# A change to a kernel

A Trainium2 kernel in raw Bass. Each change is traced through the code before it is run; then its result is given, and at the end why.

## The inputs

From the reference program:

~~~python
kernel_name = 'mk_gnn_preln_d1_gnn_r32_a22cc9'
_drawn_inputs = setup_inputs
def setup_inputs(seed: int=0):
    np.random.seed(seed)
    _w = jnp.asarray
    def _rec_inputs():
        import jax
        import jax.numpy as jnp
        _gk = jax.random.key(seed)
        x = -0.000202 + 1 * jax.random.normal(jax.random.fold_in(_gk, 1), (50000, 128), jnp.float32)
        src = jax.random.randint(jax.random.fold_in(_gk, 2), (25000,), 0, 50000, jnp.int32)
        dst = jnp.minimum((50000 * jax.random.uniform(jax.random.fold_in(_gk, 3), (25000,)) ** 2.0).astype(jnp.int32), 49999)
        _o = jnp.argsort(dst, stable=True)
        src = src[_o]
        dst = dst[_o]
        edge_weight = jax.random.uniform(jax.random.fold_in(_gk, 12), (25000,), jnp.float32, 0.0, 0.999998)
        return (x, src, dst, edge_weight)
    x, src, dst, edge_weight = _rec_inputs()
    def _L0_gnn_setup():
        import jax, jax.numpy as jnp
        import numpy as np
        N, E, H = (50000, 25000, 128)
        LN_EPS = 1e-05
        def layer_norm(x, gamma, beta):
            mu = jnp.mean(x, axis=-1, keepdims=True)
            var = jnp.mean((x - mu) ** 2, axis=-1, keepdims=True)
            return (x - mu) * jax.lax.rsqrt(var + LN_EPS) * gamma + beta
        key = jax.random.key(seed)
        ks = jax.random.split(key, 8)
        sc = 1.0 / np.sqrt(2 * H)
        return {'x': jax.random.normal(ks[0], (N, H), dtype=jnp.float32), 'edge_index': jax.random.randint(ks[1], (2, E), 0, N, dtype=jnp.int64), 'edge_weights': jax.random.uniform(ks[2], (E,), dtype=jnp.float32), 'msg_w': jax.random.normal(ks[3], (2 * H, H), dtype=jnp.float32) * sc, 'msg_b': jnp.zeros((H,), jnp.float32), 'msg_g': jnp.ones((H,), jnp.float32), 'msg_beta': jnp.zeros((H,), jnp.float32), 'upd_w': jax.random.normal(ks[4], (2 * H, H), dtype=jnp.float32) * sc, 'upd_b': jnp.zeros((H,), jnp.float32), 'upd_g': jnp.ones((H,), jnp.float32), 'upd_beta': jnp.zeros((H,), jnp.float32), 'gate_w': jax.random.normal(ks[5], (H, 1), dtype=jnp.float32) / np.sqrt(H), 'gate_b': jnp.zeros((1,), jnp.float32)}
    _L0_gnn_all = _L0_gnn_setup()
    _L0_gnn_in = {k: v for k, v in _L0_gnn_all.items() if k in ('msg_w', 'msg_b', 'msg_g', 'msg_beta', 'upd_w', 'upd_b', 'upd_g', 'upd_beta', 'gate_w', 'gate_b')}
    del _L0_gnn_all
    return {'x': x, 'src': src, 'dst': dst, 'edge_weight': edge_weight, 'L0_gnn_msg_w': _L0_gnn_in['msg_w'], 'L0_gnn_msg_b': _L0_gnn_in['msg_b'], 'L0_gnn_msg_g': _L0_gnn_in['msg_g'], 'L0_gnn_msg_beta': _L0_gnn_in['msg_beta'], 'L0_gnn_upd_w': _L0_gnn_in['upd_w'], 'L0_gnn_upd_b': _L0_gnn_in['upd_b'], 'L0_gnn_upd_g': _L0_gnn_in['upd_g'], 'L0_gnn_upd_beta': _L0_gnn_in['upd_beta'], 'L0_gnn_gate_w': _L0_gnn_in['gate_w'], 'L0_gnn_gate_b': _L0_gnn_in['gate_b']}
def setup_inputs(seed=0):
    import zlib
    import numpy as np
    out = dict(_drawn_inputs(seed))
    spreads = {'L0_gnn_msg_b': (0.0, 0.659),
     'L0_gnn_msg_g': (1.0, 0.6),
     'L0_gnn_msg_beta': (0.0, 0.8),
     'L0_gnn_upd_b': (0.0, 0.1),
     'L0_gnn_upd_g': (1.0, 0.2),
     'L0_gnn_upd_beta': (0.0, 0.276)}
    factors = {}
    for name, (base, spread) in spreads.items():
        noise = np.random.default_rng([zlib.crc32(name.encode()), seed]).standard_normal(out[name].shape)
        drawn = base * np.exp(spread * noise) if base else spread * noise
        out[name] = jnp.asarray(drawn.astype(out[name].dtype))
    for name, factor in factors.items():
        out[name] = (out[name] * factor).astype(out[name].dtype)
    return out
~~~

## The kernel

This version passes the check below. Parts that the changes do not touch are left out, as marked.

~~~python
from contextlib import ExitStack
import concourse.bass as bass
from concourse import mybir
N, E, H = 50000, 25000, 128
P = 128
G = 4
NG = -(-N // (P * G))
LAST_BASE = N - P * G
LAST_IN_PM = max(g for g in range(NG) if g % 4 == 2)
J = 196
EG = J // G
EPAD = P * J
FULL = E // J
REST = E - FULL * J
WIDE = 112
RING = 32
EARLY = 5
AHEAD = 8
REFILLED = 36
EPS = 1e-5
ROOT = float(H) ** 0.5
BIAS = 3 * H + 1
FAR = float(1 << 20)
TINY = 1e-30
NO_NODE = 1 << 17
EUN = 8
XS = 8
BORDERS1, VIOLATIONS, FLAG, BORDERS2, MATRICES, WEIGHTS, INDICES = 3, 7, 8, 10, 14, 26, 36
f32, bf16, i32 = mybir.dt.float32, mybir.dt.bfloat16, mybir.dt.int32
u32, u8 = mybir.dt.uint32, mybir.dt.uint8
ALU, ACT, AX = mybir.AluOpType, mybir.ActivationFunctionType, mybir.AxisListType
class Group:
    def __init__(self, at, turn=None, un=0, bases=None):
        self.at, self.turn, self.un, self.bases = at, turn, un, bases
    def back(self, k):
        return Group(self.at - k, self.turn, self.un, self.bases)
    def times(self, c, d=0):
        return c * self.at + d if self.turn is None else self.turn * (c * self.un) + (c * self.at + d)
    def rounds(self, c, d=0, ring=4):
        a = c * (self.at // ring) + d
        return a if self.turn is None else self.turn * (c * self.un // ring) + a
class Steps:
    def __init__(self, sem, per):
        self.sem, self.per, self.eng, self.g, self.n = sem, per, None, None, 0
    def begin(self, eng, g):
        self.eng, self.g, self.n = eng, g, 0
    def mark(self, ins):
        self.n += 1
        assert self.n <= self.per
        ins.then_inc(self.sem, 1)
    def wait(self):
        self.eng.wait_ge(self.sem, self.g.times(self.per, self.n))
    def after(self, eng, g, n=None):
        eng.wait_ge(self.sem, g.times(self.per, self.per if n is None else n))
def run_steps(eng, step, n_groups, skew, lead, un, first=0, beside=None):
    turns = (n_groups - 1 - lead) // un
    stop = lead + turns * un
    for s in range(first, lead):
        step(Group(s))
    with eng.Fori(0, turns) as i:
        bases = {}
        for u in range(un):
            step(Group(lead + u, i, un, bases))
    for s in range(stop, n_groups + skew):
        step(Group(s))
        if beside is not None and s >= n_groups:
            beside(Group(s - n_groups))
def live(g, n_groups):
    return g.turn is not None or 0 <= g.at < n_groups
def beyond(g, n):
    return g.turn is not None or g.at >= n
def build(nc, x, src, dst, edge_weight, msg_w, msg_b, msg_g, msg_beta, upd_w, upd_b, upd_g, upd_beta,
          gate_w, gate_b, out):
    ctx = ExitStack()
    nc.disable_value_cache = True
    with ctx:
        def sb(name, shape, dt=f32):
            return ctx.enter_context(nc.sbuf_tensor(name, shape, dt))
        def sem(name):
            return ctx.enter_context(nc.semaphore(name))
        def sem4(name):
            return [sem(f"{name}{i}") for i in range(4)]
        sums_dram = nc.dram_tensor("running_sums", (EPAD, H), f32).ap()
        sorted_dram = nc.dram_tensor("sorted_edges", (EPAD, 4), i32).ap()
# ... lines 85 to 88 left out
        ht_src = work[:, 8 * G * H:10 * G * H].rearrange("p (a f) -> p a f", a=2)
        t_buf = work[:, 10 * G * H:14 * G * H].rearrange("p (a k h) -> p a k h", a=4, h=H)
        dev_t = work[0:G + 1, 12 * G * H + 2 * H:13 * G * H].rearrange("p (a h) -> p a h", a=2)
        shifts = work[0:G + 1, 13 * G * H:14 * G * H]
        hrow = sb("hrow", [P, 4, G, H])
        acc = sb("acc", [P, 4, G, H])
        at_ = sb("at", [P, 2, G * H])
        xload = sb("xload", [P, XS, G, H])
        junk = sb("junk", [P, 2, G, H], bf16)
        w_all = sb("w_all", [P, 4, H])
# ... lines 99 to 123 left out
        rs = sb("rs", [P, 4, 16])
# ... lines 125 to 137 left out
        grs = sb("grs", [P, 4, G])
# ... lines 139 to 150 left out
        def pre(i, n=J):
            return prep[:, i * (J + 4):i * (J + 4) + n]
# ... lines 153 to 160 left out
        TAIL_SLOT = EG - RING
# ... lines 162 to 170 left out
        pt = ctx.enter_context(nc.psum_tensor("pt", [P, 2, G * H], f32))
        pm = ctx.enter_context(nc.psum_tensor("pm", [P, G, H], f32))
        pa = ctx.enter_context(nc.psum_tensor("pa", [P, G * H], f32))
        py = ctx.enter_context(nc.psum_tensor("py", [P, 2, G, 2 * H], f32))
# ... lines 175 to 195 left out
        s_x = [sem(f"x_loaded{i}") for i in range(XS)]
# ... lines 197 to 202 left out
        def stages(kind, names):
            return {n: Steps(sem(f"{kind}_{n}"), per) for n, per in names.items()}
# ... lines 205 to 219 left out
        nd = stages("node", {"stats": 2, "nb": 1, "gain": 3, "mix": 1, "ln": 1, "rstd": 1, "h": 1, "ht": 1, "post": 1,
                             "flip": 1, "upd": 1, "final": 1,
                             "grs": 1,
                             "devt": 1,
                             "dev": 1,
                             "shift": 1,
# ... lines 226 to 239 left out
        def rows4(v):
            return v.rearrange("p (k h) -> p k h", h=H)
        def slot(g, part, base=None, n=G):
            if g.turn is None:
                a = (g.at % RING) * 2 * G * H + part * G * H
                return rows4(ring[:, a:a + n * H])
            return rows4(ring[:, bass.ds(base + (g.at % EUN * 2 + part) * G * H, n * H)])
        def slot_base(eng, g):
            if g.turn is None:
                return None
            b = g.at // EUN
            if b not in g.bases:
                g.bases[b] = eng.snap(((g.turn + b) % (RING // EUN)) * (EUN * 2 * G * H))
            return g.bases[b]
        def one_mark(L, eng, g, ins):
            L.begin(eng, g)
            L.mark(ins)
        def row_stats(L, g, rows, at):
            for m in range(rows.shape[1]):
                last = nc.vector.bn_stats(st[:, g.at % 4, at + m, :], rows[:, m, :])
            return last
        def aggregate(L, g, n):
            for m in range(n):
                last = nc.vector.bn_aggr(mv[:, (g.at + 1) % 4, m, :], st[:, g.at % 4, m, :])
            L.mark(last)
        def moment(L, g, n, which):
            s4 = (g.at + 1) % 4
            v = st[:, g.at % 4, 0:n, :]
            if which == 0:
                nc.vector.tensor_tensor(mv[:, s4, 0:n, 0], v[:, :, 1], v[:, :, 4], ALU.add)
                nc.vector.tensor_tensor(s_dif[:, 0:n], v[:, :, 1], v[:, :, 4], ALU.subtract)
                L.mark(nc.vector.tensor_tensor(s_var[:, 0:n], v[:, :, 2], v[:, :, 5], ALU.add))
            elif which == 1:
                L.mark(nc.vector.tensor_tensor(s_dif[:, 0:n], s_dif[:, 0:n], s_dif[:, 0:n], ALU.mult))
            else:
                L.mark(nc.vector.scalar_tensor_tensor(mv[:, s4, 0:n, 1], s_dif[:, 0:n], H / 4, s_var[:, 0:n],
                                                      ALU.mult, ALU.add))
        def logs(act, d, s, k, scale=1.0):
            one_mark(d["ln"], act, s, nc.scalar.activation(lnv[:, s.at % 4, 0:k], mv[:, s.at % 4, 0:k, 1], ACT.Ln,
                                                           bias=eps_col[:, :], scale=scale))
        def rstds(act, d, s, k):
            act.wait_ge(d["ln"].sem, s.times(1, 1))
            if d is nd:
                nc.scalar.activation(dev[:, s.at % 4, :], lnv[:, s.at % 4, G:2 * G], ACT.Exp, scale=0.5)
            one_mark(d["rstd"], act, s, nc.scalar.activation(rs[:, s.at % 4, 0:k], lnv[:, s.at % 4, 0:k], ACT.Exp,
                                                             scale=-0.5))
        def minus_mean(dve, d, g, n, factor=-1.0):
            d["rstd"].after(dve, g.back(-1))
            s4 = (g.at + 1) % 4
            one_mark(d["nb"], dve, g, nc.vector.scalar_tensor_tensor(
                nb[:, s4, 0:n], mv[:, s4, 0:n, 0], factor, rs[:, s4, 0:n], ALU.mult, ALU.mult))
        def h_rows(g, dest, rows, at):
            s4 = (g.at + 1) % 4
            for m in range(rows.shape[1]):
                last = nc.scalar.activation(dest[:, m, :], rows[:, m, :], ACT.Relu, bias=nb[:, s4, at + m:at + m + 1],
                                            scale=rs[:, s4, at + m:at + m + 1])
            return last
        def squares(prod, slot, at, n=G, j=0, scale=1.0 / ROOT, width=H, k0=0):
            for k in range(n):
                last = nc.scalar.activation(junk[:, j, k0 + k, 0:width], prod[:, k, 0:width], ACT.Square, scale=scale,
                                            accum_out=mv[:, slot, at + k, 1:2])
            return last
        def post(act, g, slot, at):
            ed["upd"].after(act, g)
            squares(py[:, g.at % 2], slot, at, G, 0, 1.0)
            one_mark(ed["post"], act, g, nc.scalar.activation(ge[:, g.at % 2, :], py[:, g.at % 2, :, H], ACT.Exp,
                                                              scale=-1.0))
        def node_post(act, g, slot, first):
            q = node_q[g.at % 2]
            if first == 0:
                nd["upd"].after(act, g)
            squares(q[:, first:first + 2], slot, G + first, 2, 0, width=H - 1, k0=first)
            if first:
                one_mark(nd["post"], act, g, nc.scalar.activation(ge[:, g.at % 2, :], q[:, :, H - 1], ACT.Exp, scale=-1.0))
        def dev_row(act, g):
            nd["devt"].after(act, g)
            if beyond(g, 2):
                nd["shift"].after(act, g.back(2))
            one_mark(nd["dev"], act, g, nc.scalar.activation(dev_t[0:G, g.at % 2, :], node_d[0:G, 0, :], ACT.Copy))
        def gates(act, g, which):
            L, b = ed["gate"], g.at % 4
            if which == 0:
                ed["post"].after(act, g)
                L.begin(act, g)
                L.mark(nc.scalar.activation(e1[:, b, :], ge[:, g.at % 2, :], ACT.Ln, bias=1.0))
            else:
                L.wait()
                L.mark(nc.scalar.activation(gt[:, b, :], e1[:, b, :], ACT.Exp, scale=-1.0))
        def gated_relu(act, d, g, n=G, first=0, done=True):
            if first == 0:
                d["beta"].after(act, g)
            for k in range(first, n):
                last = nc.scalar.activation(t_buf[:, g.at % 4, k, :], t_buf[:, g.at % 4, k, :], ACT.Relu,
                                            scale=gt[:, g.at % 4, k:k + 1])
            if done:
                one_mark(d["relu"], act, g, last)
        def gain(dve, d, g, which, n=G):
            L, b = d["gain"], g.at % 4
            if which == 0:
                d["post"].after(dve, g)
                L.begin(dve, g)
                L.mark(nc.vector.tensor_scalar(e1[:, b, 0:n], ge[:, g.at % 2, 0:n], 1.0, None, ALU.add))
            elif which == 1:
                L.wait()
                L.mark(nc.vector.reciprocal(gt[:, b, 0:n], e1[:, b, 0:n]))
            else:
                L.wait()
                L.mark(nc.vector.tensor_scalar(omg[:, b, 0:n], gt[:, b, 0:n], -1.0, 1.0, ALU.mult, ALU.add))
        def scaled_gate(dve, g, slot):
            one_mark(nd["grs"], dve, g, nc.vector.tensor_tensor(grs[:, g.at % 4, :], gt[:, g.at % 4, :],
                                                                rs[:, slot, G:2 * G], ALU.mult))
        def rectified(dve, g):
            nd["shift"].after(dve, g)
            nd["grs"].after(dve, g)
            one_mark(nd["t"], dve, g, nc.vector.scalar_tensor_tensor(
                t_buf[:, g.at % 2], node_u[g.at % 4], 0.0, grs[:, g.at % 4, :].unsqueeze(2).to_broadcast([P, G, H]),
                ALU.max, ALU.mult))
        def mix_row(g, k, h, xr, dest):
            return nc.vector.scalar_tensor_tensor(dest[:, k, :], h[:, k, :], omg[:, g.at % 4, k:k + 1], xr[:, k, :],
                                                  ALU.mult, ALU.add)
        def over_rows(v, n=G):
            return v[:, :].unsqueeze(1).to_broadcast([P, n, H])
        def by_std(t, prod, slot, at, row, op=ALU.mult, n=G, before_last=None):
            for k in range(n):
                if k == n - 1 and before_last is not None:
                    before_last()
                last = nc.vector.scalar_tensor_tensor(t[:, k, :], prod[:, k, 0:H], rs[:, slot, at + k:at + k + 1],
                                                      row[:, :], ALU.mult, op)
            return last
        def beta(dve, d, g, t, by, n=G):
            d["gamma"].after(dve, g)
            one_mark(d["beta"], dve, g, nc.vector.tensor_tensor(t, t, over_rows(by, n), ALU.add))
        def final(dve, d, g, dest, term, ready):
            d["mix"].after(dve, g)
            d[ready].after(dve, g)
            one_mark(d["final"], dve, g, nc.vector.tensor_tensor(dest, dest, term, ALU.add))
        block = ctx.enter_context(nc.Block())
        @block.sync
        def _(sp):
# ... lines 379 to 384 left out
            def base(g):
                return LAST_BASE if g.turn is None and g.at == NG - 1 else g.times(P * G)
            def rows(t, g):
                b = base(g)
                v = t[b:b + P * G, :] if g.turn is None else t[bass.ds(b, P * G), :]
                return v.rearrange("(p k) h -> p k h", k=G)
            def node_step(s):
                if live(s, NG):
                    if beyond(s, XS):
                        nd["mix"].after(sp, s.back(XS))
                    sp.dma_start(xload[:, s.at % XS], rows(x, s)).then_inc(s_x[s.at % XS], 16)
                g = s.back(XS)
                if live(g, NG):
                    nd["final"].after(sp, g)
                    if g.turn is None and g.at == NG - 1:
                        q = g.back(1)
                        sp.wait_ge(s_st[q.at % 4], q.rounds(16, 16))
                    sp.dma_start(rows(out, g), o[:, g.at % 4]).then_inc(s_st[g.at % 4], 16)
            for g in range(XS):
# ... lines 404 to 408 left out
            sums_v = sums_dram.rearrange("(p j) h -> p j h", j=J)
            def edge_step(g):
                ed["sum"].after(sp, g)
                c = g.times(G)
                v = sums_v[:, c:c + G, :] if g.turn is None else sums_v[:, bass.ds(c, G), :]
                sp.dma_start(v, acc[:, g.at % 4]).then_inc(s_sums[g.at % 4], 16)
# ... lines 415 to 421 left out
        def _(pool):
# ... lines 423 to 455 left out
            def gather(dest, rows, idx, s):
                pool.indirect_dma_start(out=dest, out_offset=None, in_=rows,
                                        in_offset=bass.IndirectOffsetOnAxis(ap=idx, axis=0),
                                        **(if_tail if rows is x else {})).then_inc(s, 16)
            def scatter(rows, idx, s):
                pool.indirect_dma_start(out=out, out_offset=bass.IndirectOffsetOnAxis(ap=idx, axis=0),
                                        in_=rows, in_offset=None, **if_tail).then_inc(s, 16)
            def gather_src(g, k):
                if k == 0 and g >= 4:
                    pool.wait_ge(s_gsrc[g % 4], G * 16 * (g // 4))
                c = g * G + k
                gather(slot(Group(g), 0)[:, k, :], x, src_i[:, c:c + 1], s_gsrc[g % 4])
            def gather_dst(g, k):
                if k == 0 and g >= 4:
                    pool.wait_ge(s_gdst[g % 4], G * 16 * (g // 4))
                c = g * G + k
                gather(slot(Group(g), 1)[:, k, :], x, gidx[:, c:c + 1], s_gdst[g % 4])
            pool.wait_ge(s_prep, BORDERS2)
            for g in range(EARLY):
# ... lines 475 to 480 left out
            for g in range(NG):
# ... lines 482 to 484 left out
                done = upto
                nd["mix"].after(pool, Group(g))
            for g in range(AHEAD):
                ed["h"].after(pool, Group(g), 1)
                for k in range(G):
                    gather_src(g + RING, k)
# ... lines 491 to 495 left out
            for g in range(EG):
                if g == EG - 2:
                    for i in range(4):
                        pool.wait_ge(s_sums[i], 16 * len(range(i, EG, 4)))
                    gather(tail_f, sums_dram, tidx[:, 2:3], s_tf)
                pool.wait_ge(ed["final"].sem, g + 1)
                for k in range(G):
                    c = g * G + k
# ... lines 504 to 508 left out
                if g == TAIL_SLOT:
                    gather(tail_x, x, tidx[:, 0:1], s_tx)
            pool.wait_ge(tl["final"].sem, 1)
            scatter(tail_o, tidx[:, 1:2], s_to)
            pool.wait_ge(s_to, 16)
        @block.vector
        def _(dve):
            prep_n = [0]
            def link(ins):
                prep_n[0] += 1
                ins.then_inc(s_prep, 1)
                dve.wait_ge(s_prep, prep_n[0])
            nc.vector.memset(src_i[:, :], 0)
            nc.vector.memset(dst_i[:, :], NO_NODE)
            nc.vector.memset(w_f[:, :], 0.0).then_inc(s_memset, 1)
            nc.vector.memset(shifts[:, :], 0.0).then_inc(s_zero, 1)
            nc.vector.memset(cont[:, :], 0.0)
            nc.vector.memset(mv[:, :, :, :], 1.0)
            link(nc.vector.memset(ones_j, 1.0))
            dve.wait_ge(s_dst, 3 * 16)
            dve.wait_ge(s_const, 2)
            def node_step(s):
                g = s.back(4)
                fin, new = live(g, NG), live(s, NG)
                if fin:
                    gain(dve, nd, g, 0)
                if new:
                    dve.wait_ge(s_x[s.at % XS], s.rounds(16, 16, XS))
                    L = nd["stats"]
                    row_stats(L, s, xload[:, s.at % XS, 0:1], 0)
                if fin:
                    gain(dve, nd, g, 1)
                if new:
                    row_stats(L, s, xload[:, s.at % XS, 1:2], 1)
                if fin:
                    gain(dve, nd, g, 2)
                if live(s.back(1), NG):
                    minus_mean(dve, nd, s.back(1), G)
                if fin:
                    nd["rstd"].after(dve, s)
                    scaled_gate(dve, g, s.at % 4)
                if new:
                    L.begin(dve, s)
                if fin:
                    if beyond(g, 4):
                        dve.wait_ge(s_st[g.at % 4], g.rounds(16))
                    nd["gain"].after(dve, g)
                for k in range(G):
                    if fin:
                        if new and k == 2:
                            L.mark(ins)
                        if new and k == G - 1:
                            L.wait()
                        last = mix_row(g, k, hrow[:, g.at % 4], xload[:, g.at % XS], o[:, g.at % 4])
                    if new and k < 2:
                        ins = row_stats(L, s, xload[:, s.at % XS, 2 + k:3 + k], 2 + k)
                if fin:
                    one_mark(nd["mix"], dve, g, last)
                elif new:
                    L.mark(ins)
                    L.wait()
                if new:
                    aggregate(L, s, G)
                if live(s.back(5), NG):
                    rectified(dve, s.back(5))
                f = s.back(6)
                if live(f, NG):
                    final(dve, nd, f, o[:, f.at % 4], t_buf[:, f.at % 2], "t")
            def border_columns():
                link(nc.vector.tensor_copy(dst_f, dst_i[:, :]))
                nc.vector.tensor_scalar(dbf, ones[:, :], dst_f[:, 0:1], None, ALU.mult)
                link(nc.vector.tensor_scalar(dbl, ones[:, :], dst_f[:, J - 1:J], None, ALU.mult))
            border_columns()
            assert prep_n[0] == BORDERS1, prep_n
            nc.vector.tensor_tensor(viol[:, 0:J - 1], dst_f[:, 0:J - 1], dst_f[:, 1:J], ALU.is_gt)
            link(nc.vector.memset(viol[:, J - 1:J], 0.0))
            link(nc.vector.reduce_sum(col[:, 0:1], viol, AX.X))
            dve.wait_ge(s_prep_pe, 1)
            link(nc.vector.scalar_tensor_tensor(scr, pm[:, 0, :], dst_f[:, J - 1:J], below[:, :],
                                                ALU.is_lt, ALU.mult, accum_out=col[:, 1:2]))
# ... lines 589 to 595 left out
            with dve.If(unordered > 0):
                fall = [0]
                def flink(ins, n=None):
                    fall[0] += 1
                    ins.then_inc(s_fall, 1)
                    dve.wait_ge(s_fall, fall[0] if n is None else n)
                nc.vector.memset(keys[:, E:EPAD], float(NO_NODE))
                nc.vector.memset(rec[:, :], 0)
# ... lines 604 to 727 left out
            def edge_step(s):
# ... lines 729 to 739 left out
                if new:
                    dve.wait_ge(s_gsrc[s.at % 4], s.rounds(G * 16, G * 16))
                    at = slot_base(dve, s)
                    L = ed["stats"]
                    row_stats(L, s, slot(s, 0, at), 0)
                if live(s.back(1), EG):
                    minus_mean(dve, ed, s.back(1), 2 * G, -0.5)
                f = s.back(9)
                if live(f, EG):
                    final(dve, ed, f, o[:, f.at % 4], t_buf[:, f.at % 4], "relu")
                q = s.back(3)
                if live(q, EG):
                    if beyond(q, 4):
                        dve.wait_ge(s_sums[q.at % 4], q.rounds(16))
                    ed["rstd"].after(dve, s)
                    one_mark(ed["gamma_m"], dve, q, by_std(acc[:, q.at % 4], pm, s.at % 4, 2 * G, be_msg, ALU.add))
                if fin:
                    if beyond(g, 4):
                        dve.wait_ge(s_scat[g.at % 4], g.rounds(16 * G))
                    else:
                        dve.wait_ge(s_st[g.at], 16 * len(range(g.at, NG, 4)))
                    ed["rstd"].after(dve, s)
                    one_mark(ed["gamma"], dve, g, by_std(t_buf[:, g.at % 4], py[:, g.at % 2], s.at % 4, 3 * G, g_upd))
                    beta(dve, ed, g, t_buf[:, g.at % 4], be_upd)
                if new:
                    L.begin(dve, s)
                    dve.wait_ge(s_gdst[s.at % 4], s.rounds(G * 16, G * 16))
                    L.mark(row_stats(L, s, slot(s, 1, at), G))
                if live(q, EG):
                    weights = cw[:, q.at % 4, G:2 * G]
                    ed["cw"].after(dve, q)
                    ed["gamma_m"].after(dve, q)
                    one_mark(ed["msgw"], dve, q, nc.vector.scalar_tensor_tensor(
                        acc[:, q.at % 4], acc[:, q.at % 4], 0.0, weights.unsqueeze(2).to_broadcast([P, G, H]),
                        ALU.max, ALU.mult))
                if fin:
                    ed["rest"].after(dve, g)
                    fat = slot_base(dve, g)
                if summing:
                    ed["msgw"].after(dve, m)
                    before = acc[:, (m.at - 1) % 4, G - 1, :]
                    S = ed["sum"]
                    S.begin(dve, m)
                for k in range(G):
                    if summing:
                        if k:
                            S.wait()
                        S.mark(nc.vector.scalar_tensor_tensor(acc[:, m.at % 4, k, :], before, cw[:, m.at % 4, k:k + 1],
                                                              acc[:, m.at % 4, k, :], ALU.mult, ALU.add))
                        before = acc[:, m.at % 4, k, :]
                    if fin:
                        last = mix_row(g, k, h_dst[:, (g.at + NG) % XS], slot(g, 1, fat), o[:, g.at % 4])
                    if new and k in (0, 2):
                        L.wait()
                        moment(L, s, 2 * G, k // 2)
                if fin:
                    one_mark(ed["mix"], dve, g, last)
                if new:
                    L.wait()
                    moment(L, s, 2 * G, 2)
            run_steps(dve, node_step, NG, 6, 9, 8, first=4, beside=edge_step)
            z = Group(0)
            tx, th = tail_x.unsqueeze(1), tail_h.unsqueeze(1)
            def tail_step(s):
                L = tl["stats"]
                if s.at == 1:
                    dve.wait_ge(s_tx, 16)
                    L.begin(dve, z)
                    L.mark(nc.vector.bn_stats(tail_st[:, :], tail_x))
                elif s.at == 2:
                    L.wait()
                    L.mark(nc.vector.bn_aggr(tail_mv[:, 0, :], tail_st[:, :]))
                elif s.at == 4:
                    tl["rstd"].after(dve, z)
                    one_mark(tl["nb"], dve, z, nc.vector.scalar_tensor_tensor(
                        tail_nb[:, :], tail_mv[:, 0, 0:1], -1.0, tail_rs[:, 0:1], ALU.mult, ALU.mult))
            run_steps(dve, edge_step, EG, 9, 2 * EUN, EUN, first=6, beside=tail_step)
            tl["msg"].after(dve, z)
            dve.wait_ge(s_tf, 16)
            one_mark(tl["sum"], dve, z, nc.vector.tensor_tensor(tail_a, pm[:, 0, :], tail_f, ALU.add))
            for k in range(3):
                gain(dve, tl, z, k, 1)
            tl["gain"].after(dve, z)
            one_mark(tl["mix"], dve, z, mix_row(z, 0, th, tx, tail_o.unsqueeze(1)))
            ed["final"].after(dve, Group(EG - 1))
            dve.wait_ge(tl["rstd"].sem, 2)
            one_mark(tl["gamma"], dve, z, nc.vector.scalar_tensor_tensor(
                t_buf[:, 0, 0, :], py[:, 0, 0, 0:H], tail_rs[:, 1:2], g_upd[:, :], ALU.mult, ALU.mult))
            beta(dve, tl, z, t_buf[:, 0, 0:1], be_upd, 1)
            final(dve, tl, z, tail_o.unsqueeze(1), t_buf[:, 0, 0:1], "relu")
        @block.scalar
        def _(act):
# ... lines 832 to 841 left out
            act.wait_ge(s_zero, 1)
            for k in range(G):
                act.dma_start(shifts[k:k + 1, k * H:(k + 1) * H], upd_beta.rearrange("(a h) -> a h", a=1)
                              ).then_inc(s_w, 16)
            nc.scalar.preload_act_table_set("natural_log_exp_and_others")
            act.wait_ge(s_prep, BORDERS1)
            def evacuate(d, g, dest, source, func, stage, flip):
                d[flip].after(act, g)
                one_mark(d[stage], act, g, nc.scalar.activation(dest, source, func))
            def node_step(s):
                if live(s.back(1), NG):
                    nd["stats"].after(act, s.back(1))
                if live(s.back(4), NG):
                    nd["post"].after(act, s.back(4))
                logs(act, nd, s, 2 * G)
                p = s.back(3)
                if live(p, NG):
                    node_post(act, p, (s.at + 1) % 4, 0)
                rstds(act, nd, s, 2 * G)
                if live(p, NG):
                    node_post(act, p, (s.at + 1) % 4, 2)
                g = s.back(2)
                if live(g, NG):
                    evacuate(nd, g, ht_dst[:, g.at % 4, :], pt[:, 0, :], ACT.Copy, "ht", "flip")
                if live(s.back(4), NG):
                    dev_row(act, s.back(4))
                g = s.back(1)
                if live(g, NG):
                    nd["nb"].after(act, g)
                    one_mark(nd["h"], act, g, h_rows(g, hrow[:, g.at % 4], xload[:, g.at % XS], 0))
            def edge_step(s):
                if live(s.back(1), EG):
                    ed["stats"].after(act, s.back(1))
                if live(s.back(7), EG):
                    ed["post"].after(act, s.back(7))
                if live(s.back(3), EG):
                    ed["square_m"].after(act, s.back(3))
                logs(act, ed, s, 4 * G, 1.0 / H)
                g = s.back(2)
                if live(g, EG):
                    ed["flip"].after(act, g)
                    nc.scalar.activation(ht_src[:, g.at % 2, :], pt[:, 0, :], ACT.Copy)
                rstds(act, ed, s, 4 * G)
                if live(g, EG):
                    one_mark(ed["ht"], act, g, nc.scalar.activation(ht_dst[:, (g.at + NG) % 4, :], pt[:, 1, :], ACT.Copy))
                g = s.back(5)
                if live(g, EG):
                    evacuate(ed, g, at_[:, g.at % 2, :], pa[:, :], ACT.Copy, "at", "aflip")
                if live(s.back(8), EG):
                    ed["gate"].after(act, s.back(8))
                    gated_relu(act, ed, s.back(8))
                if live(s.back(6), EG):
                    post(act, s.back(6), (s.at + 1) % 4, 3 * G)
                g = s.back(1)
                if live(g, EG):
                    ed["nb"].after(act, g)
                    at = slot_base(act, g)
                    H_ = ed["h"]
                    H_.begin(act, g)
                    H_.mark(h_rows(g, hrow[:, (g.at + NG) % 4], slot(g, 0, at), 0))
                if live(s.back(6), EG):
                    gates(act, s.back(6), 0)
                if live(g, EG):
                    H_.mark(h_rows(g, h_dst[:, (g.at + NG) % XS], slot(g, 1, at), G))
                if live(s.back(6), EG):
                    gates(act, s.back(6), 1)
                if live(s.back(2), EG):
                    ed["msg"].after(act, s.back(2))
                    one_mark(ed["square_m"], act, s.back(2), squares(pm, (s.at + 1) % 4, 2 * G, G, 1, 1.0))
            run_steps(act, node_step, NG, 4, 9, 8, beside=edge_step)
            z = Group(0)
            def tail_std(n):
                nc.scalar.activation(tail_ln[:, n:n + 1], tail_mv[:, n, 1:2], ACT.Ln, bias=eps_col[:, :]
                                     ).then_inc(tl["ln"].sem, 1)
                act.wait_ge(tl["ln"].sem, n + 1)
                nc.scalar.activation(tail_rs[:, n:n + 1], tail_ln[:, n:n + 1], ACT.Exp, scale=-0.5
                                     ).then_inc(tl["rstd"].sem, 1)
            def tail_step(s):
                if s.at == 3:
                    tl["stats"].after(act, z)
                    tail_std(0)
                elif s.at == 5:
                    tl["nb"].after(act, z)
                    one_mark(tl["h"], act, z, nc.scalar.activation(tail_h, tail_x, ACT.Relu, bias=tail_nb[:, :],
                                                                   scale=tail_rs[:, 0:1]))
            run_steps(act, edge_step, EG, 8, 2 * EUN, EUN, first=4, beside=tail_step)
            evacuate(tl, z, ht_dst[:, 0, 0:H], pt[:, 0, 0:H], ACT.Copy, "ht", "flip")
            evacuate(tl, z, at_[:, 1, 0:H], pa[:, 0:H], ACT.Copy, "at", "aflip")
            tl["upd"].after(act, z)
            nc.scalar.activation(junk[:, 0, 0, :], py[:, 0, 0, 0:H], ACT.Square, scale=float(H) ** -0.5,
                                 accum_out=tail_mv[:, 1, 1:2])
            one_mark(tl["post"], act, z, nc.scalar.activation(ge[:, 0, 0:1], py[:, 0, 0:1, H], ACT.Exp, scale=-1.0))
            tl["post"].after(act, z)
            tail_std(1)
            gated_relu(act, tl, z, 1)
        @block.tensor
        def _(pe):
            def flip(dest, rows):
                for k in range(rows.shape[1]):
                    last = nc.tensor.transpose(dest[:, k * H:(k + 1) * H], rows[:, k, :], ident[:, :])
                return last
            def put_bias(dest, lo, hi):
                n = dest.shape[1]
                nc.tensor.matmul(dest, ones3[:, :], bias3[:, lo:hi].unsqueeze(1).to_broadcast([3, n, hi - lo]),
                                 start=True, stop=False)
            def spread(dest, column_spread):
                return nc.tensor.matmul(dest, column_spread, ident[:, :], start=True, stop=True)
# ... lines 949 to 954 left out
            spread(pm[:, 0, :], dbf)
            spread(pm[:, 1, :], dbl).then_inc(s_prep_pe, 1)
            pe.wait_ge(s_prep, MATRICES)
            nc.tensor.matmul(pm[:, 2, 0:1], carry_m[:, :], col[:, 9:10], start=True, stop=True)
            nc.tensor.matmul(pm[:, 2, 1:2], m2, col[:, 10:11], start=True, stop=True).then_inc(s_prep_pe, 1)
            def node_step(s):
                g = s.back(2)
                if live(g, NG):
                    nd["h"].after(pe, g)
                    if beyond(g, 1):
                        nd["ht"].after(pe, g.back(1))
                    one_mark(nd["flip"], pe, g, flip(pt[:, 0, :], hrow[:, g.at % 4]))
                v = s.back(4)
                if live(v, NG):
                    nd["rstd"].after(pe, s)
                    if beyond(v, 1):
                        nd["dev"].after(pe, v.back(1))
                    one_mark(nd["devt"], pe, v, nc.tensor.transpose(node_d[0:G, 0, :], dev[:, s.at % 4, :], ident[:, :]))
                v = s.back(5)
                if live(v, NG):
                    nd["dev"].after(pe, v)
                    one_mark(nd["shift"], pe, v, nc.tensor.matmul(node_u[v.at % 4], dev_t[:, v.at % 2, :], rows4(shifts),
                                                                  start=False, stop=True))
                if live(g, NG):
                    nd["ht"].after(pe, g)
                    if beyond(g, 4):
                        nd["t"].after(pe, g.back(4))
                    for k in range(G):
                        nc.tensor.matmul(node_u[g.at % 4][:, k, :], ht_dst[:, g.at % 4, k * H:(k + 1) * H], w_n,
                                         start=k == 0, stop=False)
                    if beyond(g, 2):
                        nd["post"].after(pe, g.back(2))
                    q = node_q[g.at % 2]
                    put_bias(q, 2 * H + 1, BIAS)
                    for k in range(G):
                        last = nc.tensor.matmul(q[:, k, :], ht_dst[:, g.at % 4, k * H:(k + 1) * H], w_q[:, :],
                                                start=False, stop=k == G - 1)
                    one_mark(nd["upd"], pe, g, last)
            def edge_step(s):
                g = s.back(5)
                if live(g, EG):
# ... lines 996 to 998 left out
                if live(g, EG):
                    ed["ht"].after(pe, g)
                    if beyond(g, 1):
                        ed["gamma_m"].after(pe, g.back(1))
                    else:
                        nd["t"].after(pe, Group(LAST_IN_PM))
                    put_bias(pm[:, :, :], 0, H)
                    for k in range(G):
# ... lines 1007 to 1012 left out
                if live(g, EG):
                    if beyond(g, 2):
                        ed["gamma"].after(pe, g.back(2))
                    else:
                        nd["t"].after(pe, Group(NG - 1))
                    ed["at"].after(pe, g)
                    for k in range(0, G, 2):
                        put_bias(py[:, g.at % 2, k:k + 2, 0:H + 1], H, 2 * H + 1)
                    for k in range(G):
                        nc.tensor.matmul(py[:, g.at % 2, k, 0:H], at_[:, g.at % 2, k * H:(k + 1) * H], w_all[:, 3, :],
                                         start=False, stop=False)
                        last = nc.tensor.matmul(py[:, g.at % 2, k, 0:H + 1], ht_dst[:, (g.at + NG) % 4, k * H:(k + 1) * H],
                                                w_u1[:, :], start=False, stop=k % 2 == 1)
                    one_mark(ed["upd"], pe, g, last)
                g = s.back(1)
                if live(g, EG):
                    ed["h"].after(pe, g)
                    if not beyond(g, 1):
                        nd["post"].after(pe, Group(NG - 1))
                    flip(pt[:, 0, :], hrow[:, (g.at + NG) % 4])
                    one_mark(ed["flip"], pe, g, flip(pt[:, 1, :], h_dst[:, (g.at + NG) % XS]))
            node_step(Group(0))
            node_step(Group(1))
            pe.wait_ge(s_b3, 2 * 16)
            pe.wait_ge(s_prep, WEIGHTS)
            run_steps(pe, node_step, NG, 5, 9, 8, first=2, beside=edge_step)
            run_steps(pe, edge_step, EG, 5, 2 * EUN, EUN, first=5)
            z = Group(0)
            nc.tensor.matmul(pm[:, 0, :], carry_m[:, :], acc[:, (EG - 1) % 4, G - 1, :], start=True, stop=True
                             ).then_inc(tl["msg"].sem, 1)
            tl["h"].after(pe, z)
            nc.tensor.transpose(pt[:, 0, 0:H], tail_h, ident[:, :]).then_inc(tl["flip"].sem, 1)
            pe.wait_ge(tl["sum"].sem, 1)
            nc.tensor.transpose(pa[:, 0:H], tail_a, ident[:, :]).then_inc(tl["aflip"].sem, 1)
            tl["ht"].after(pe, z)
            tl["at"].after(pe, z)
            put_bias(py[:, 0, 0:1, 0:H + 1], H, 2 * H + 1)
            nc.tensor.matmul(py[:, 0, 0, 0:H], at_[:, 1, 0:H], w_all[:, 3, :], start=False, stop=False)
            nc.tensor.matmul(py[:, 0, 0, 0:H + 1], ht_dst[:, 0, 0:H], w_u1[:, :], start=False, stop=True
                             ).then_inc(tl["upd"].sem, 1)
INPUTS = ["x", "src", "dst", "edge_weight"] + ["L0_gnn_" + n for n in (
    "msg_w", "msg_b", "msg_g", "msg_beta", "upd_w", "upd_b", "upd_g", "upd_beta", "gate_w", "gate_b")]
def kernel(**inputs):
# ... lines 1056 to 1060 left out
    for name in INPUTS:
        a = np.ascontiguousarray(inputs[name])
        arrays[f"in_{name}"] = a
        args.append(nc.dram_tensor(f"in_{name}", a.shape, mybir.dt.from_np(a.dtype), kind="ExternalInput").ap())
    out = nc.dram_tensor("out", (N, H), f32, kind="ExternalOutput").ap()
# ... lines 1066 to 1069 left out
~~~

## The check

Each version is built for the chip and then run in the instruction-level simulator with its race detector on. The run must end, and the outputs must be finite and agree with the reference within bounds. A version can fail by a data race, a semaphore race, a deadlock, NaN or inf, wrong values, a read of memory that it has not written, or a refusal by the build. The simulator fills memory that was never written with NaN and refuses most reads of bytes that still belong to an earlier tile.

## Change 1, to the kernel above

~~~diff
--- before.py
+++ after.py
@@ -20,6 +20,7 @@
 EPS = 1e-5
 ROOT = float(H) ** 0.5
 BIAS = 3 * H + 1
+LAG = 4
 FAR = float(1 << 20)
 TINY = 1e-30
 NO_NODE = 1 << 17
@@ -52,7 +53,7 @@
         self.eng.wait_ge(self.sem, self.g.times(self.per, self.n))
     def after(self, eng, g, n=None):
         eng.wait_ge(self.sem, g.times(self.per, self.per if n is None else n))
-def run_steps(eng, step, n_groups, skew, lead, un, first=0, beside=None):
+def run_steps(eng, step, n_groups, skew, lead, un, first=0, beside=None, lag=0):
     turns = (n_groups - 1 - lead) // un
     stop = lead + turns * un
     for s in range(first, lead):
@@ -63,8 +64,8 @@
             step(Group(lead + u, i, un, bases))
     for s in range(stop, n_groups + skew):
         step(Group(s))
-        if beside is not None and s >= n_groups:
-            beside(Group(s - n_groups))
+        if beside is not None and s >= n_groups + lag:
+            beside(Group(s - n_groups - lag))
 def live(g, n_groups):
     return g.turn is not None or 0 <= g.at < n_groups
 def beyond(g, n):
@@ -528,52 +529,41 @@
             dve.wait_ge(s_dst, 3 * 16)
             dve.wait_ge(s_const, 2)
             def node_step(s):
-                g = s.back(4)
+                g, v = s.back(4), s.back(5)
                 fin, new = live(g, NG), live(s, NG)
+                L = nd["stats"]
+                if new:
+                    dve.wait_ge(s_x[s.at % XS], s.rounds(16, 16, XS))
+                    row_stats(L, s, xload[:, s.at % XS, 0:2], 0)
+                if live(s.back(1), NG):
+                    minus_mean(dve, nd, s.back(1), G)
+                if live(v, NG):
+                    nd["rstd"].after(dve, s)
+                    scaled_gate(dve, v, s.at % 4)
+                f = s.back(7)
+                if live(f, NG):
+                    final(dve, nd, f, o[:, f.at % 4], t_buf[:, f.at % 2], "t")
+                if new:
+                    L.begin(dve, s)
+                    L.mark(row_stats(L, s, xload[:, s.at % XS, 2:4], 2))
                 if fin:
                     gain(dve, nd, g, 0)
+                if live(s.back(6), NG):
+                    rectified(dve, s.back(6))
                 if new:
-                    dve.wait_ge(s_x[s.at % XS], s.rounds(16, 16, XS))
-                    L = nd["stats"]
-                    row_stats(L, s, xload[:, s.at % XS, 0:1], 0)
+                    L.wait()
                 if fin:
                     gain(dve, nd, g, 1)
                 if new:
-                    row_stats(L, s, xload[:, s.at % XS, 1:2], 1)
+                    aggregate(L, s, G)
                 if fin:
                     gain(dve, nd, g, 2)
-                if live(s.back(1), NG):
-                    minus_mean(dve, nd, s.back(1), G)
-                if fin:
-                    nd["rstd"].after(dve, s)
-                    scaled_gate(dve, g, s.at % 4)
-                if new:
-                    L.begin(dve, s)
-                if fin:
                     if beyond(g, 4):
                         dve.wait_ge(s_st[g.at % 4], g.rounds(16))
                     nd["gain"].after(dve, g)
-                for k in range(G):
-                    if fin:
-                        if new and k == 2:
-                            L.mark(ins)
-                        if new and k == G - 1:
-                            L.wait()
+                    for k in range(G):
                         last = mix_row(g, k, hrow[:, g.at % 4], xload[:, g.at % XS], o[:, g.at % 4])
-                    if new and k < 2:
-                        ins = row_stats(L, s, xload[:, s.at % XS, 2 + k:3 + k], 2 + k)
-                if fin:
                     one_mark(nd["mix"], dve, g, last)
-                elif new:
-                    L.mark(ins)
-                    L.wait()
-                if new:
-                    aggregate(L, s, G)
-                if live(s.back(5), NG):
-                    rectified(dve, s.back(5))
-                f = s.back(6)
-                if live(f, NG):
-                    final(dve, nd, f, o[:, f.at % 4], t_buf[:, f.at % 2], "t")
             def border_columns():
                 link(nc.vector.tensor_copy(dst_f, dst_i[:, :]))
                 nc.vector.tensor_scalar(dbf, ones[:, :], dst_f[:, 0:1], None, ALU.mult)
@@ -797,7 +787,7 @@
                 if new:
                     L.wait()
                     moment(L, s, 2 * G, 2)
-            run_steps(dve, node_step, NG, 6, 9, 8, first=4, beside=edge_step)
+            run_steps(dve, node_step, NG, 7, 9, 8, first=4, beside=edge_step, lag=LAG)
             z = Group(0)
             tx, th = tail_x.unsqueeze(1), tail_h.unsqueeze(1)
             def tail_step(s):
@@ -813,7 +803,7 @@
                     tl["rstd"].after(dve, z)
                     one_mark(tl["nb"], dve, z, nc.vector.scalar_tensor_tensor(
                         tail_nb[:, :], tail_mv[:, 0, 0:1], -1.0, tail_rs[:, 0:1], ALU.mult, ALU.mult))
-            run_steps(dve, edge_step, EG, 9, 2 * EUN, EUN, first=6, beside=tail_step)
+            run_steps(dve, edge_step, EG, 9, 2 * EUN, EUN, first=7 - LAG, beside=tail_step)
             tl["msg"].after(dve, z)
             dve.wait_ge(s_tf, 16)
             one_mark(tl["sum"], dve, z, nc.vector.tensor_tensor(tail_a, pm[:, 0, :], tail_f, ALU.add))
@@ -851,10 +841,10 @@
             def node_step(s):
                 if live(s.back(1), NG):
                     nd["stats"].after(act, s.back(1))
-                if live(s.back(4), NG):
-                    nd["post"].after(act, s.back(4))
+                if live(s.back(5), NG):
+                    nd["post"].after(act, s.back(5))
                 logs(act, nd, s, 2 * G)
-                p = s.back(3)
+                p = s.back(4)
                 if live(p, NG):
                     node_post(act, p, (s.at + 1) % 4, 0)
                 rstds(act, nd, s, 2 * G)
@@ -863,8 +853,8 @@
                 g = s.back(2)
                 if live(g, NG):
                     evacuate(nd, g, ht_dst[:, g.at % 4, :], pt[:, 0, :], ACT.Copy, "ht", "flip")
-                if live(s.back(4), NG):
-                    dev_row(act, s.back(4))
+                if live(s.back(5), NG):
+                    dev_row(act, s.back(5))
                 g = s.back(1)
                 if live(g, NG):
                     nd["nb"].after(act, g)
@@ -876,6 +866,8 @@
                     ed["post"].after(act, s.back(7))
                 if live(s.back(3), EG):
                     ed["square_m"].after(act, s.back(3))
+                if not beyond(s, 3):
+                    nd["grs"].after(act, Group(NG - 3 + s.at))
                 logs(act, ed, s, 4 * G, 1.0 / H)
                 g = s.back(2)
                 if live(g, EG):
@@ -908,7 +900,7 @@
                 if live(s.back(2), EG):
                     ed["msg"].after(act, s.back(2))
                     one_mark(ed["square_m"], act, s.back(2), squares(pm, (s.at + 1) % 4, 2 * G, G, 1, 1.0))
-            run_steps(act, node_step, NG, 4, 9, 8, beside=edge_step)
+            run_steps(act, node_step, NG, 5, 9, 8, beside=edge_step, lag=LAG)
             z = Group(0)
             def tail_std(n):
                 nc.scalar.activation(tail_ln[:, n:n + 1], tail_mv[:, n, 1:2], ACT.Ln, bias=eps_col[:, :]
@@ -924,7 +916,7 @@
                     tl["nb"].after(act, z)
                     one_mark(tl["h"], act, z, nc.scalar.activation(tail_h, tail_x, ACT.Relu, bias=tail_nb[:, :],
                                                                    scale=tail_rs[:, 0:1]))
-            run_steps(act, edge_step, EG, 8, 2 * EUN, EUN, first=4, beside=tail_step)
+            run_steps(act, edge_step, EG, 8, 2 * EUN, EUN, first=5 - LAG, beside=tail_step)
             evacuate(tl, z, ht_dst[:, 0, 0:H], pt[:, 0, 0:H], ACT.Copy, "ht", "flip")
             evacuate(tl, z, at_[:, 1, 0:H], pa[:, 0:H], ACT.Copy, "at", "aflip")
             tl["upd"].after(act, z)
@@ -964,17 +956,18 @@
                     if beyond(g, 1):
                         nd["ht"].after(pe, g.back(1))
                     one_mark(nd["flip"], pe, g, flip(pt[:, 0, :], hrow[:, g.at % 4]))
-                v = s.back(4)
+                v = s.back(5)
                 if live(v, NG):
                     nd["rstd"].after(pe, s)
                     if beyond(v, 1):
                         nd["dev"].after(pe, v.back(1))
                     one_mark(nd["devt"], pe, v, nc.tensor.transpose(node_d[0:G, 0, :], dev[:, s.at % 4, :], ident[:, :]))
-                v = s.back(5)
+                v = s.back(6)
                 if live(v, NG):
                     nd["dev"].after(pe, v)
                     one_mark(nd["shift"], pe, v, nc.tensor.matmul(node_u[v.at % 4], dev_t[:, v.at % 2, :], rows4(shifts),
                                                                   start=False, stop=True))
+                g = s.back(3)
                 if live(g, NG):
                     nd["ht"].after(pe, g)
                     if beyond(g, 4):
@@ -1031,12 +1024,12 @@
                         nd["post"].after(pe, Group(NG - 1))
                     flip(pt[:, 0, :], hrow[:, (g.at + NG) % 4])
                     one_mark(ed["flip"], pe, g, flip(pt[:, 1, :], h_dst[:, (g.at + NG) % XS]))
-            node_step(Group(0))
-            node_step(Group(1))
+            for g in range(3):
+                node_step(Group(g))
             pe.wait_ge(s_b3, 2 * 16)
             pe.wait_ge(s_prep, WEIGHTS)
-            run_steps(pe, node_step, NG, 5, 9, 8, first=2, beside=edge_step)
-            run_steps(pe, edge_step, EG, 5, 2 * EUN, EUN, first=5)
+            run_steps(pe, node_step, NG, 6, 9, 8, first=3, beside=edge_step, lag=LAG)
+            run_steps(pe, edge_step, EG, 5, 2 * EUN, EUN, first=6 - LAG)
             z = Group(0)
             nc.tensor.matmul(pm[:, 0, :], carry_m[:, :], acc[:, (EG - 1) % 4, G - 1, :], start=True, stop=True
                              ).then_inc(tl["msg"].sem, 1)
~~~

### Trace

1. Hunks in order.
- `LAG = 4`; `run_steps` gains `lag`, so `beside` gets `Group(s - n_groups - lag)`.
- DVE `node_step`: reordered. `scaled_gate` goes to group s-5, `rectified` to s-6, `final` to s-7; gain and mix stay at s-4. Touches st, mv, rs, grs, t_buf, o.
- DVE `run_steps`: skew 7, lag 4; the edge loop starts at `7 - LAG` = 3.
- ACT `node_step`: `node_post` goes to s-4, the post wait and `dev_row` to s-5. Touches ge, mv, dev_t.
- ACT `edge_step`: new grs wait for steps 0 to 2. Skew 5; edge loop starts at 1.
- PE `node_step`: devt s-5, shift s-6, u/q matmuls s-3. Touches node_d, node_u, node_q. Three early steps; skew 6; edge loop starts at 2.

2. Step counts. NG = 98, so turns = (98-1-9)//8 = 11 and stop = 97. DVE runs node steps to 104, with edge steps 0, 1, 2 beside 102, 103, 104; the next is 3. ACT runs to 102, with edge 0 beside; the next is 1. PE runs to 103, with edges 0 and 1; the next is 2. No step is lost or doubled. Last uses fit: `final` of 97 at DVE 104, `rectified` of 97 at DVE 103, shift of 97 at PE 103, `dev_row` of 97 at ACT 102. In the Fori the first s is 9: s-7 = 2 is live, and each `beyond` that becomes true holds for the real index (s-4 = 5 against 4, s-3 = 6 against 4, s-5 = 4 against 2).

3. Do the slots of the post statistics still meet? ACT step s posts p = s-4 into mv slot (s+1)%4, columns G:2G. Step s+1 runs `logs` on that slot after `nd["post"].after(act, s.back(5))`, which is the same p. `dev` and `rs` slot (s+1)%4 then belong to group (s+1)-5. DVE uses `scaled_gate(dve, v, s.at % 4)` with v = s-5, and PE transposes `dev[:, s.at % 4, :]` for v = s-5. They agree. The first post, group 0 at step 4, goes to slot 1 and is used at step 5. Earlier reads see the memset 1.0.

4. Is there a wait cycle among the engines? At step s, PE flip(s-2) needs h(s-2) and ht(s-3), both ACT s-1. devt(s-5) needs rstd(s). ACT reaches rstd(s) after stats(s-1) from DVE s-1 and upd(s-4) from PE s-1. ACT then needs flip(s-2) and devt(s-5), both PE s, and nb(s-1), issued by DVE s after rstd(s). shift(s-6) needs dev(s-6), ACT s-1. The u/q matmuls of s-3 need ht(s-3), t(s-7) from DVE s-1 and, for q, post(s-5) from ACT s-1. DVE s needs post(s-4) from ACT s and shift(s-6) from PE s, neither of which waits for a later part of DVE s. The order is acyclic.

5. Stats marks: `L.mark(row_stats(... 2:4 ...))`, `L.wait()`, then `aggregate` marks again: two, against "stats": 2. The wait precedes the read of st, as needed since the Trainium skill says the pipeline drain does not make a same-engine read-after-write safe on VectorE. `scaled_gate` reads gt of s-5, written in step s-1, where `nd["gain"].after(dve, g)` ran before the mix. `rectified` waits for grs, and `final` waits for mix and t.

6. ge has two slots. Can ACT overwrite one too early? ACT s writes ge for s-4; the earlier reader is gain 0 of s-6 at DVE s-2. In the body, stats(s-1) comes from DVE s-1, later. At the end stats is not live: ACT 100 writes for 96, with its reader gain(94) at DVE 98. ACT 100 waits upd(96), PE 99, which waits t(92), and `rectified` of 92 is in DVE 98 after gain 0. ACT 101 writes for 97, with reader gain(95) at DVE 99; upd(97) at PE 100 waits t(93), DVE 99, again after gain 0. The placement of `rectified` after gain 0 supplies the order.

7. Other reuse. t_buf: `final` of s-7 reads slot (s-7)%2 before `rectified` writes (s-6)%2, whose previous reader was `final` of s-8 one step earlier. o: mix(g) at g+4 needs the store of g-4, whose `final` ran at DVE g+3. SP can issue it because its load of x for g+4 needs only mix(g-4), DVE g. hrow: ACT s writes group s-1 after nb(s-1), which follows mix(s-5) on DVE.

8. PSUM. node_u of g is opened at PE g+3 and receives the shift at g+6. The groups opened between are g+1 and g+2, in other `% 4` entries; g+4 waits t(g). The span of three steps is the old one. The map of node_u, node_q and node_d onto banks is left out, but no lifetime became longer. node_q: `put_bias` for g waits post(g-2). node_d: devt(v) waits dev(v-1).

9. Node drain against edges: rs. Edge `rstds` 0, 1, 2 write rs slots 0, 1, 2 over columns 0:16. The last node readers are `scaled_gate` at DVE 100, 101, 102, slots 0, 1, 2, for groups 95, 96, 97. The new wait names NG-3+s = 95, 96, 97: exact. Slot 3 is last read at DVE 99. DVE edge 2 comes after node 104, and grs(97) at 102 does not depend on ACT edge 2, so no cycle.

10. mv at the seam. DVE edges 0, 1, 2 write slots 1, 2, 3. Node `logs` 101 and 102 read slots 1 and 2; DVE 102 waited rstd(102), which follows both on ACT. With LAG the order holds.

11. Node rs at ACT 102 overwrites slot 2, read by DVE 98. ACT 101 had waited upd(97), hence t(93) from DVE 99. Closed.

12. Edge flips: PE edge 1 follows node 103, whose shift waited dev(97), and it waits post(97), so pt is free. py waits t(97), and pm waits t(94). dev_t and shifts lie in t_buf slots 2 and 3; edge gamma writes those well after `rectified` 97, which waited shift(97). edge_step's lines 996-998 are left out, but aflip consumes edge sums that DVE makes after node step 103.

13. Early PE: `node_step(Group(2))` now flips group 0 before `pe.wait_ge(s_prep, WEIGHTS)`. It needs h(0), hence ACT 1 and DVE 1, neither needing PE node work. It uses ident, already used by `spread`, and writes pt bank 0. The printed preparation uses pm; lines 949-954 and parts of the DVE preparation are not printed. Weights are first read at PE step 3, after the waits. DVE steps 0 to 3 gained no wait.

14. Weighing: counts, slots, marks and drain order all close. The riskiest new access is edge `rstds` overwriting rs while node gates still drain, closed by `nd["grs"].after(act, Group(NG - 3 + s.at))`. What remains open is unseen preparation beside the early flip. The forecast is a pass.

Verdict before the run: it passes the check (chance of passing: 86 in 100).

### Result

The version passed the check. It also gave the right result on a Trainium2 chip.

## Why change 1 passed

A near version failed with a data race:

~~~text
RaceCondition: Single-core race (core 0)
WRITE(rs) without proper synchronization with prior op READ(rs) which is DVE instruction #1926, but this WRITE is only synchronized with DVE instructions through #1909.
Prior Instruction I-2508 : DVE TensorTensor wait:S[node_rstd]>=101 out=[dt.float32@grs_set+12:[[16, 128], [1, 4]]] in=[dt.float32@gt_set+12:[[16, 128], [1, 4]], dt.float32@rs_set+4:[[64, 128], [1, 4]]] op=AluOpType.mult  update:S[node_grs]++1
Current Instruction I-6558 : ACT Activation wait:S[edge_ln]>=1 out=[dt.float32@rs_set:[[64, 128], [1, 16]]] in=[dt.float32@lnv_set:[[64, 128], [1, 16]], 0, -0.5, 0] func=ActivationFunctionType.Exp  update:S[edge_rstd]++1
~~~

From that version to this one:

~~~diff
--- before.py
+++ after.py
@@ -21,5 +21,5 @@
 ROOT = float(H) ** 0.5
 BIAS = 3 * H + 1
-LAG = 2
+LAG = 4
 FAR = float(1 << 20)
 TINY = 1e-30
@@ -867,4 +867,6 @@
                 if live(s.back(3), EG):
                     ed["square_m"].after(act, s.back(3))
+                if not beyond(s, 3):
+                    nd["grs"].after(act, Group(NG - 3 + s.at))
                 logs(act, ed, s, 4 * G, 1.0 / H)
                 g = s.back(2)
~~~

The likeliest break is the seam where ACT starts edge steps while DVE still drains node gates. `rstds` for edge 0 writes `rs` slot 0, columns 0 to 15. DVE step 100 still reads slot 0, columns 4 to 7, in `scaled_gate(dve, v, s.at % 4)` for group 95.

The message names that pair. The reader waits for `node_rstd` 101, which is step 100, and reads `rs_set+4`; the writer waits for `edge_ln` 1, which is edge step 0. The write was ordered with DVE only through #1909, while the read is #1926.

Two things differ: the value of `LAG`, and a wait added in two lines. With `LAG = 2`, edge 0 on ACT followed node step 100; with `LAG = 4` it follows step 102. By the printed waits, ACT steps 101 and 102 reach DVE only through t(93) of step 99, so the lag alone would leave the pair open (not run). `nd["grs"].after(act, Group(NG - 3 + s.at))` closes it: edges 0, 1 and 2 wait for groups 95, 96 and 97, the last readers of slots 0, 1 and 2. The lag likely also keeps `mv` safe: at 2, DVE edge 0 beside step 100 would write slot 1, which ACT's `logs` of step 101 reads.

The rule comes from the message: a write must be ordered after the earlier read by the other engine.

The trace in hindsight. The forecast was right. Step 9 decided it: it found edge `rstds` overwriting `rs` slots 0 to 2 and matched groups 95, 96 and 97 to DVE steps 100, 101 and 102. That is the near version's pair, and step 14 named it as the riskiest access. Step 10 rightly gave the lag its part for `mv`.



Step 8 left the bank map open, and steps 12 and 13 rested partly on left-out lines (`edge_step` on PE, the preparation). The simulator's pass reports no race there in that run; the right result on a chip is a separate observation. The trace did not examine `ht_dst`, which PE now reads one step later; the result shows no fault from it.

To carry over. When a software pipeline is deepened and a second loop reuses its ring slots during the drain, match each first write of the second loop to the last read by the other engine, and find the wait that covers that read; delaying the second loop's start does not by itself order the two unless it puts the write behind such a wait.
